# A change to a kernel

A Trainium2 kernel in raw Bass. Each change is traced through the code before it is run; then its result is given, and at the end why.

## The inputs

The reference program's inputs, by name, type and shape:

~~~text
L0_attn_x: float32 [8, 512, 256]
L0_attn_log_A_real: float32 [256, 64]
L0_attn_A_imag: float32 [256, 64]
L0_attn_C_re: float32 [256, 64]
L0_attn_C_im: float32 [256, 64]
L0_attn_log_dt: float32 [256]
L0_attn_D: float32 [256]
L0_attn_ln_w: float32 [256]
L0_attn_ln_b: float32 [256]
L0_ffn_ln_g: float32 [256]
L0_ffn_ln_b: float32 [256]
L0_ffn_rW: float32 [256, 8]
L0_ffn_rb: float32 [8]
L0_ffn_W1: float32 [8, 256, 512]
L0_ffn_b1: float32 [8, 512]
L0_ffn_W2: float32 [8, 512, 256]
L0_ffn_b2: float32 [8, 256]
~~~

## The kernel

This version passes the check below. Parts that the changes do not touch are left out, as marked.

~~~python
import concourse.bass as bass
from concourse import mybir
from concourse.alu_op_type import AluOpType as ALU
F32 = mybir.dt.float32
F32R = mybir.dt.float32r
BF16 = mybir.dt.bfloat16
I32 = mybir.dt.int32
U32 = mybir.dt.uint32
ACT = mybir.ActivationFunctionType
AX = mybir.AxisListType
P = 128
B, T, H, N = 8, 512, 256, 64
E, F = 8, 512
# ... lines 14 to 20 stand in the diff
ROWS = E * REGION
ROUND = 12582912.0
TURN = 6.283185
W = H + 2
TRASH = 2 * B * T
UNROLL = 6
KB = 1024
BASE = 16512
class Seq:
    def __init__(self, eng, sem):
        self.eng, self.sem, self.n = eng, sem, 0
    def inc(self, ins):
        ins.then_inc(self.sem, 1)
        self.n += 1
# ... lines 35 to 41 stand in the diff
        if name not in sems:
            sems[name] = nc.alloc_semaphore(name)
# ... lines 44 to 53 stand in the diff
    o0 = 128 * KB + 64
    zn += [at(f"zn{i}", [P, 4, W], F32, o0 + 4 * (i - 2) * 4 * W) for i in (2, 3)]
    xn = at("xn", [P, 4, H], F32, o0)
    pm = [at(f"pm{i}", [P, 2, 2, H], F32, o0 + (4 + 4 * i) * KB) for i in range(2)]
    ft = at("ft", [P, 2, 2, T], F32, o0 + 12 * KB)
    it = at("it", [P, 2, KT, 2 * P], F32, o0 + 20 * KB)
    yf = [at(f"yf{i}", [P, 2, KT, H], F32, o0 + (28 + 8 * i) * KB) for i in range(2)]
    lag = at("lag", [P, KT, 2 * KT, P], F32, 64 * KB)
    tmp = [at(f"tmp{i}", [P, 2, 2, H], F32, o0 + (44 + 4 * i) * KB) for i in range(2)]
    s_sb = at("s_sb", [P, 2, H], F32, o0 + 52 * KB)
    r = at("r", [P, 4, H], F32, o0 + 54 * KB)
    o = at("o", [P, 4, H], F32, o0 + 58 * KB)
# ... lines 66 to 86 stand in the diff
    sd = at("sd", [P, 4, 4], F32, c0 + 1792)
    eps = at("eps", [P, 2], F32, c0 + 1856)
    rs = at("rs", [P, 4, 8], F32, c0 + 1920)
    gb = at("gb", [P, 2, 2], F32, c0 + 2048)
    rw_sb = at("rw_sb", [P, 2, E], F32, c0 + 2080)
    rb_sb = at("rb_sb", [P, E], F32, c0 + 2144)
    mx = at("mx", [P, 4, 8], F32, c0 + 2176)
    mi = at("mi", [P, 4, 8], U32, c0 + 2304)
    mif = at("mif", [P, 2, 4], F32, c0 + 2432)
    oh = at("oh", [P, 2, 4, E], F32, c0 + 2464)
    mask = at("mask", [P, 4, E], BF16, c0 + 2720)
    msum = at("msum", [P, E], F32, c0 + 2784)
    carry = at("carry", [P, E], F32, c0 + 2816)
    carry_b = at("carry_b", [P, E], BF16, c0 + 2848)
    posf = at("posf", [P, 4, E], F32, c0 + 2880)
    prod = at("prod", [P, 2, 4, E], F32, c0 + 3008)
# ... lines 103 to 138 left out
    cmp_t = at("cmp_t", [P, TILES + 1, E], F32, o0 + 57 * KB)
    cmp_n = at("cmp_n", [P, TILES + 1, E], F32, o0 + 60 * KB)
    tf = at("tf", [P, 3, TILES + 1], F32, o0 + 63 * KB)
    iot = at("iot", [P, 2, TILES + 1], F32, o0 + 65 * KB)
    ya = at("ya", [P, B, 2, 4, H], F32, 0)
    diag = [at(f"diag{i}", [P, 2, 4, P], F32, o0 + (28 + 4 * i) * KB) for i in range(2)]
    acc = at("acc", [P, B, 4, H], F32, 64 * KB)
    psum = nc.alloc_psum_tensor("psum", [P, 8 * 512], F32)
    def bank(n, w=1):
        return psum[:, 512 * n:512 * (n + w)]
    fw = [[bank(2 * i + c).rearrange("p (k h) -> p k h", k=2) for c in range(2)] for i in range(2)]
    iv = [bank(4 + c) for c in range(2)]
    tp = [bank(6), bank(7)]
    tp_last = {B - 2: [bank(2), bank(3)], B - 1: [bank(0), bank(1)]}
    ps_z = [bank(7 * i)[:, 0:256].rearrange("p (k t) -> p k t", k=2) for i in range(2)]
# ... lines 154 to 162 stand in the diff
    def rep(a, parts=P):
        return bass.AP(a.tensor, a.offset, [[0, parts]] + [list(q) for q in a.ap])
    def hn(a):
        return a.rearrange("(t p) n -> p t n", p=P)
# ... lines 167 to 196 left out
    def route(b):
        return tp_last.get(b, tp)
# ... lines 199 to 208 left out
    with nc.Block() as block:
        @block.sync
        def _(sp):
            sp.dma_start(dtv[:, 0, :], ldt.rearrange("(t p) -> p t", p=P),
                         allow_slow_non_contiguous=True).then_inc(sem("in_modes"), 16)
# ... lines 214 to 223 stand in the diff
            sp.dma_start(lwb[:, 1, :], rep(ln_b)).then_inc(sem("in_small"), 16)
            sp.dma_start(gb[:, 0, :], ffn_g.rearrange("(t p) -> p t", p=P),
                         allow_slow_non_contiguous=True).then_inc(sem("in_small"), 16)
            sp.dma_start(gb[:, 1, :], ffn_b.rearrange("(t p) -> p t", p=P),
                         allow_slow_non_contiguous=True).then_inc(sem("in_small"), 16)
# ... lines 229 to 248 stand in the diff
            for e in range(5):
                if e == 4:
                    sp.wait_ge(sem("kf_mm"), 2)
                load_expert(sp, e)
            def store_x1(lo, hi):
                for b in range(lo, hi):
                    sp.wait_ge(sem("x1_ready"), b + 1)
                    sp.dma_start(x1_dram[:, b], xs[b][:, :, :]).then_inc(sem("x1_stored"), 16)
# ... lines 257 to 272 left out
            sp.dma_start(tri[:, :, :], tile_tab[:, 0:E * E].rearrange("p (a b) -> p a b", a=E)).then_inc(sem("in_e"), 16)
            sp.dma_start(iot[:, :, :], tile_tab[:, E * E:TAB].rearrange("p (a b) -> p a b", a=2)).then_inc(sem("in_e"), 16)
# ... lines 275 to 316 left out
        @block.scalar
        def _(act):
            seq = Seq(act, sem("act_seq"))
            def sigma(row, slot):
# ... lines 321 to 323 left out
                nc.scalar.activation(sd[:, slot, :], mv[slot][:, :, 1], ACT.Sqrt, bias=eps[:, slot // 3:slot // 3 + 1],
                                     scale=1.0 + EPS if slot == 3 else 1.0).then_inc(sem(f"sd{slot}"), 1)
            def normalise(new):
                act.wait_ge(sem("st_x"), new.b + 1)
                if not new.first():
                    act.wait_ge(sem("pm_ready"), 2 * new.b)
                for k in range(4):
# ... lines 331 to 386 stand in the diff
                if 2 <= mid.b < 6:
                    act.wait_ge(sem(f"scattered{mid.par}"), 64 * (mid.b - mid.par))
                elif mid.b == 6:
                    act.wait_ge(sem("fwd_mm"), 2 * B)
                for k in range(4):
                    last = nc.scalar.activation(zn[buf(mid.b)][:, k, 0:H], xs[mid.b][:, k],
                                                ACT.Identity, bias=rs[:, 3, 4 + k:5 + k], scale=rs[:, 3, k:k + 1])
                last.then_inc(sem("zn_ready"), 1)
            def split_high(e):
                act.wait_ge(sem(f"in_w{e}"), 32)
                nc.scalar.copy(ws[:, e, 0], w_raw[e][:, :]).then_inc(sem("w_high"), 1)
            def step(n):
                new, inv, cur, mid, tail = (Row(n, k) for k in (2, 0, -1, -2, -LAG))
# ... lines 400 to 403 left out
                if cur.live:
                    act.wait_ge(sem("st_r"), cur.b + 1)
                    for k in range(4):
                        last = nc.scalar.activation(r[:, k], r[:, k], ACT.Identity, bias=rs[:, 2, 4 + k:5 + k],
                                                    scale=rs[:, 2, k:k + 1])
                    last.then_inc(sem("r_norm"), 1)
                if tail.live:
# ... lines 411 to 413 left out
                    for k in range(2):
                        nc.scalar.activation(zt[:, k, :], route(tail.b)[k], ACT.Identity, bias=gb[:, 1, k:k + 1],
                                             scale=gb[:, 0, k:k + 1]).then_inc(sem("zt_ready"), 1)
# ... lines 417 to 420 left out
                if cur.live:
# ... lines 422 to 425 left out
                    for k in range(4):
                        last = nc.scalar.activation(dl[:, k], o[:, k], ACT.Identity, bias=rs[:, 1, 4 + k:5 + k],
                                                    scale=rs[:, 1, k:k + 1])
                    last.then_inc(sem("dl_ready"), 1)
                if inv.live:
                    act.wait_ge(sem("inv_mm"), inv.b + 1)
                    if not inv.first():
                        act.wait_ge(sem("r_ready"), inv.b)
                    nc.scalar.copy(s_sb[:, :, :], iv[1].rearrange("p (j h) -> p j h", j=2)).then_inc(sem("s_copied"), 1)
# ... lines 435 to 438 left out
            for u in range(2):
                act.wait_ge(sem("kf_mm"), u + 1)
                nc.scalar.copy(kf[:, 1, 2 * u:2 * u + 2],
                               bank(6 + u).rearrange("p (k h) -> p k h", k=2)).then_inc(sem(f"kf_ready{u}"), 1)
            steps(step)
            act.wait_ge(sem("pad_set"), 1)
            nc.scalar.activation(rsm[:, 0], stat1[:, :, 1, :], ACT.Sqrt, bias=eps[:, 0:1]).then_inc(sem("rsm_sd"), 1)
            split_high(E - 1)
            act.wait_ge(sem("wsm_sub"), 1)
            nc.scalar.activation(wsm[:, :, :, :], wsm[:, :, :, :], ACT.Exp).then_inc(sem("wsm_exp"), 1)
            def part(i, par, u):
                t, q = i + 2, par
                if live(t):
# ... lines 452 to 454 left out
                    for k in range(2):
                        last = nc.scalar.activation(z_f[:, k], ps_z[q][:, k], ACT.Identity, bias=gb[:, 1, k:k + 1],
                                                    scale=gb[:, 0, k:k + 1])
                    last.then_inc(sem("zf_ready"), 1)
                t, q = i, par
                if live(t):
# ... lines 461 to 463 left out
                    nc.scalar.copy(h_hl[q][:, 0], ps_t[q]).then_inc(sem("h_high"), 1)
# ... lines 465 to 471 left out
            def base(n):
                b = back(n)
                for k in range(4):
                    last = nc.scalar.activation(acc[:, bass.ds(n, 1), k].rearrange("p a h -> p (a h)"),
                                                x1m[:, bass.ds(b, 1), k].rearrange("p a h -> p (a h)"), ACT.Identity,
                                                bias=rsm[:, 1, bass.ds(b, 1), k], scale=rsm[:, 0, bass.ds(b, 1), k])
                last.then_inc(sem("m_base"), 1)
            def close(b, par):
                act.wait_ge(sem("m_var"), b + 1)
                nc.scalar.activation(rm[:, par, 0, :], mvm[par][:, :, 1], ACT.Sqrt, bias=eps[:, 0:1]).then_inc(sem("m_sd"), 1)
                act.wait_ge(sem("m_rs"), b + 1)
                for k in range(4):
                    row = acc[:, bass.ds(b, 1), k].rearrange("p a h -> p (a h)")
                    last = nc.scalar.activation(row, row, ACT.Identity,
                                                bias=rm[:, par, 2, k:k + 1], scale=rm[:, par, 1, k:k + 1])
# ... lines 487 to 505 left out
        @block.vector
        def _(dve):
            seq = Seq(dve, sem("dve_seq"))
            V = nc.vector
            def do(ins, fill=iter(())):
                seq.inc(ins)
                for other in fill:
                    other()
                    break
                seq.wait()
            def stats(src, slot):
                for k in range(4):
                    last = V.bn_stats(st[:, slot, k, :], src(k))
                do(last)
                for k in range(4):
# ... lines 521 to 625 stand in the diff
                if row.first():
                    dve.wait_ge(sem("kf_mm"), u + 1)
                    for k in range(2):
                        last = V.tensor_tensor(kf[:, 0, 2 * u + k], bank(4 + u)[:, k * H:(k + 1) * H], d_rep[:, :], ALU.add)
# ... lines 630 to 638 left out
                ks = slice(2 * u, 2 * u + 2)
# ... lines 640 to 652 left out
            def split_low(e):
                dve.wait_ge(sem("w_high"), e + 1)
                V.tensor_tensor(ws[:, e, 1], w_raw[e][:, :], ws[:, e, 0].bitcast(F32), ALU.subtract).then_inc(sem("w_low"), 1)
# ... lines 656 to 687 left out
            def step(n):
# ... lines 689 to 707 left out
                if cur.live:
# ... lines 709 to 711 left out
                    V.tensor_tensor(r[:, 2:4], c, s_sb[:, :, :], ALU.subtract).then_inc(sem("r_ready"), 1)
                    dve.wait_ge(sem("r_ready"), cur.b + 1)
                    stats(lambda k: r[:, k], 2)
                if new.live and new.b > 1:
                    if new.b == 2:
                        dve.wait_ge(sem("in_x2"), 96)
# ... lines 718 to 742 left out
                if mid.live and n < B and tail.live:
                    dve.wait_ge(sem("x1_ready"), mid.b + 1)
                    fill = [lambda k=k: V.bn_stats(st[:, 3, k, :], xs[mid.b][:, k]) for k in range(4)]
# ... lines 746 to 756 left out
            dve.wait_ge(sem("in_small"), 128)
            seq.inc(V.tensor_scalar(d_rep[:, :], d_rep[:, :], 1.0, None, ALU.add))
            dve.wait_ge(sem("in_x"), 32)
# ... lines 760 to 765 stand in the diff
            do(V.tensor_copy(cnt[:, 0], tp[1][:, 0:E]))
            V.memset(zpad[:, 0:H], 0.0)
            V.memset(zpad[:, H + 1:W], -1.0)
            V.tensor_scalar(zpad[:, H:H + 1], tok[:, 0, 0:1], 1.0 / (4 * B), float(TRASH), ALU.mult, ALU.add)
# ... lines 770 to 773 left out
            do(V.tensor_scalar(cnt[:, 1], cnt[:, 1], ROUND, ROUND, ALU.add, ALU.subtract))
            dve.wait_ge(sem("in_e"), 32)
            do(V.tensor_tensor(tri[:, :, :], tri[:, :, :], cnt[:, 1].unsqueeze(1).to_broadcast([P, E, E]), ALU.mult))
            do(V.tensor_reduce(cnt[:, 2], tri[:, :, :], AX.X, ALU.add))
            NT = TILES + 1
            do(V.tensor_tensor(cmp_t[:, :, :], cnt[:, 2].unsqueeze(1).to_broadcast([P, NT, E]),
                               iot[:, 0].unsqueeze(2).to_broadcast([P, NT, E]), ALU.is_le))
# ... lines 781 to 790 left out
            V.tensor_tensor(wsm[:, :, :, :], mx_all[:, :, :, :], mx_all[:, :, :, 0:1].to_broadcast([P, B, 4, E]),
                            ALU.subtract).then_inc(sem("wsm_sub"), 1)
# ... lines 793 to 809 left out
            def part(i, par, u):
                t, q = i + 2, par
                if live(t):
# ... lines 813 to 823 left out
                    V.tensor_tensor(z_hl[q][:, 1], z_f[:, :, :], z_hl[q][:, 0].bitcast(F32),
                                    ALU.subtract).then_inc(sem("z_split"), 1)
# ... lines 826 to 834 left out
                if live(t):
                    dve.wait_ge(sem("h_high"), t + 1)
                    V.tensor_tensor(h_hl[q][:, 1], ps_t[q], h_hl[q][:, 0].bitcast(F32),
                                    ALU.subtract).then_inc(sem("h_split"), 1)
# ... lines 839 to 864 left out
            def scale(b, par):
                dve.wait_ge(sem("m_sd"), b + 1)
                V.reciprocal(rm[:, par, 1, :], rm[:, par, 0, :]).then_inc(sem("m_inv"), 1)
# ... lines 868 to 875 left out
            for n in range(3):
                mix(n + 1, (n + 1) % 2)
                scale(n, n % 2)
# ... lines 879 to 881 left out
            with dve.Fori(1, B // 2 - 1) as j:
                mix(j * 2 + 2, 0)
                scale(j * 2 + 1, 1)
                add(j * 2)
                mix(j * 2 + 3, 1)
                scale(j * 2 + 2, 0)
                add(j * 2 + 1)
            scale(B - 1, 1)
            add(B - 2)
            add(B - 1)
# ... lines 892 to 915 stand in the diff
                ks = slice(2 * u, 2 * u + 2)
                G.tensor_tensor(yf[par][:, 0, ks], yf[par][:, 0, ks], tmp[u][:, 0],
                                ALU.subtract).then_inc(sem("yf_ready"), 1)
                G.tensor_tensor(yf[par][:, 1, ks], yf[par][:, 1, ks], tmp[u][:, 1],
                                ALU.add).then_inc(sem("yf_ready"), 1)
            def fold(new):
# ... lines 922 to 924 left out
                G.tensor_tensor(pm[new.par][:, 0], xn[:, 0:2], xn[:, 2:4], ALU.add).then_inc(sem("pm_ready"), 1)
                G.tensor_tensor(pm[new.par][:, 1], xn[:, 0:2], xn[:, 2:4], ALU.subtract).then_inc(sem("pm_ready"), 1)
            def split_low(e):
                pool.wait_ge(sem("w_high"), e + 1)
                G.tensor_tensor(ws[:, e, 1], w_raw[e][:, :], ws[:, e, 0].bitcast(F32), ALU.subtract).then_inc(sem("w_low"), 1)
            def step(n):
# ... lines 931 to 937 left out
                if cur.live:
                    pool.wait_ge(sem("dl_ready"), cur.b + 1)
                    G.tensor_tensor(xs[cur.b][:, :, :], xs[cur.b][:, :, :], dl[:, :, :], ALU.add).then_inc(sem("x1_ready"), 1)
# ... lines 941 to 966 left out
            def weights(n, par):
# ... lines 968 to 970 left out
                G.tensor_tensor(diag[par][:, :, :, :], ident[:, :].unsqueeze(1).unsqueeze(1).to_broadcast([P, 2, 4, P]),
                                w.unsqueeze(3).to_broadcast([P, 2, 4, P]), ALU.mult).then_inc(sem("m_diag"), 1)
# ... lines 973 to 979 left out
        @block.tensor
        def _(pe):
            TE = nc.tensor
            for q in range(4):
                if q % 2 == 0:
                    pe.wait_ge(sem("k_quant" if q else "k_ua"), 1)
                for ht in range(2):
                    last = TE.transpose(bank(0, 2)[:, q * H + ht * P:q * H + ht * P + P],
# ... lines 988 to 1000 stand in the diff
                pe.wait_ge(sem("pm_ready"), 2 * row.b + 2)
                if not row.first():
                    pe.wait_ge(sem("mult_done"), n - 1)
                for c in range(2):
                    for k in range(2):
                        kt = 2 * u + k
                        for t in range(2):
# ... lines 1008 to 1031 stand in the diff
                        pe.wait_ge(sem(f"kf_ready{u}"), 2)
                pe.wait_ge(sem("yf_ready"), 4 * row.b + 4)
                if not row.first():
                    pe.wait_ge(sem("r_ready"), row.b)
                for c in range(2):
                    for k in range(KT):
                        last = TE.matmul(iv[c][:, j * H:(j + 1) * H], it[:, c, k, j * P:(j + 1) * P],
                                         yf[row.par][:, c, k], start=k == 0, stop=k == KT - 1)
# ... lines 1040 to 1086 left out
            TE.matmul(tp[1][:, 0:E], upper[:, 1, :], carry_b[:, :], start=True, stop=True).then_inc(sem("cnt_mm"), 1)
# ... lines 1088 to 1132 left out
            def mix(n, par):
# ... lines 1134 to 1138 left out
                for k in range(4):
                    for c in (1, 0):
                        last = TE.matmul(ps_mix[par][:, k * H:(k + 1) * H], diag[par][:, c, k],
                                         ya[:, bass.ds(n, 1), c, k].rearrange("p a h -> p (a h)"),
                                         start=c == 1, stop=c == 0)
                last.then_inc(sem("m_sum"), 1)
            pe.wait_ge(sem("y_ready"), TILES)
            mix(0, 0)
            mix(1, 1)
# ... lines 1148 to 1155 stand in the diff
USES = ("st_x", "st_o", "st_r", "st_x1")
def consts():
    import numpy as np
    t = np.arange(T // 2)
    k = np.arange(T)
    ang = np.pi / 2048 * (((2 * k[None, :] + 1) * (2 * t[:, None] - 511)) % 4096)
    f = np.stack([np.cos(ang), -np.sin(ang)])
    fwd = f.reshape(2, 2, P, T).transpose(2, 0, 1, 3)
    inv = (f / T).transpose(0, 2, 1).reshape(2, KT, P, T // 2).transpose(2, 0, 1, 3)
# ... lines 1165 to 1182 stand in the diff
    import numpy as np
    import concourse.bacc as bacc
    from concourse.bass_utils import run_bass_kernel_spmd
    x = np.asarray(inputs["L0_attn_x"])
    half = [x[:, :T // 2], x[:, :T // 2 - 1:-1]]
    x = np.concatenate([a.reshape(B, 2, P, H) for a in half], 1).transpose(2, 0, 1, 3)
# ... lines 1189 to 1192 left out
    for i, a in enumerate(arrays):
        name = f"in_{i}_dram"
        given[name] = np.ascontiguousarray(a)
        args.append(nc.dram_tensor(name, given[name].shape, mybir.dt.from_np(given[name].dtype), kind="ExternalInput").ap())
    out = nc.dram_tensor("out_dram", (P, B, 4, H), F32, kind="ExternalOutput").ap()
# ... lines 1198 to 1201 left out
~~~

## The check

Each version is built for the chip and then run in the instruction-level simulator with its race detector on. The run must end, and the outputs must be finite and agree with the reference within bounds. A version can fail by a data race, a semaphore race, a deadlock, NaN or inf, wrong values, a read of memory that it has not written, or a refusal by the build. The simulator fills memory that was never written with NaN and refuses most reads of bytes that still belong to an earlier tile. The race detector takes semaphore waits and drains, with what follows from them, as order. Queue order serves between TensorE's matmuls and transposes, except in the row-tile case below; on another engine it does not order a compute instruction's write after an earlier compute instruction's read, whatever the distance. It also counts as data races, when nothing orders them, two engines on one PSUM bank and 32-partition quadrant, reads included; two matmuls from different row tiles of one tiling mode into one bank and quadrant; and two Pool instructions in which different Q7 cores both read or both write the same 16 partitions, the cores being counted from each operand's start partition. A wait on an engine's compute instruction covers its earlier compute instructions. Most reads of SBUF or PSUM bytes last written under another tensor's name are refused, padding included.

## Change 1, to the kernel above

~~~diff
--- before.py
+++ after.py
@@ -14,7 +14,8 @@
 EPS = 1e-5
 KT = T // P
 QN, PN = 32, 16
-SLOTS = QN + 2 * PN
+QH, PH = QN // 2, PN // 2
+GROUP = 4
 REGION = B * T + P
 LAG = 3
 TILES = 2 * B * T // P + E - 1
@@ -35,7 +36,7 @@
     def wait(self):
         self.eng.wait_ge(self.sem, self.n)
 TAB = E * E + 2 * (TILES + 1)
-def program(nc, x, fwd_tab, inv_tab, lag_tab, slot_scale, slot_off, ident_in, upper_in, tile_tab, lar, aim, cre, cim,
+def program(nc, x, fwd_tab, inv_tab, lag_tab, swap_in, phase_in, ident_in, upper_in, tile_tab, lar, aim, cre, cim,
             ldt, d_skip, ln_w, ln_b, ffn_g, ffn_b, r_w, r_b, w1, b1, w2, b2, out, dbg=None):
     sems = {}
     def sem(name):
@@ -44,10 +45,12 @@
         return sems[name]
     def at(name, shape, dt, off):
         return nc.alloc_sbuf_tensor_at(name, shape, dt, offset=BASE + off)
-    v = at("v", [P, SLOTS, H], F32, 0)
-    mag_p = at("mag_p", [P, PN, H], F32, 64 * KB)
+    o0 = 128 * KB + 64
+    vq = at("vq", [P, H, QN], F32, 0)
+    tq = at("tq", [P, QH, H], F32, o0 + 12 * KB)
+    vp = at("vp", [P, PN, H], F32, 32 * KB)
+    mag_p = at("mag_p", [P, PN, H], F32, 48 * KB)
     mag_q = at("mag_q", [P, QN, H], F32, 96 * KB)
-    mag = {QN: mag_p[:, :, :], 0: mag_q[:, 0:PN], PN: mag_q[:, PN:QN]}
     xs = [at(f"xs{b}", [P, 4, H], F32, k * KB) for b, k in enumerate((80, 84, 88, 92, 96, 100, 112, 116))]
     kf = at("kf", [P, 2, KT, H], F32, 104 * KB)
     zn = [at(f"zn{i}", [P, 4, W], F32, 120 * KB + 4 * i * 4 * W) for i in range(2)]
@@ -66,21 +69,23 @@
     dl = at("dl", [P, 4, H], F32, o0 + 62 * KB)
     zt = at("zt", [P, 2, T], F32, o0 + 66 * KB)
     lwb = at("lwb", [P, 2, H], F32, o0 + 70 * KB)
-    k_sb = at("k_sb", [P, 64 * QN], F32, o0 + 44 * KB)
-    kh = at("kh", [P, 2, T], F32, o0 + 54 * KB)
+    turn_p = at("turn_p", [P, PH, H], F32, o0 + 28 * KB)
+    turn_q = at("turn_q", [P, QH, H], F32, o0 + 36 * KB)
+    by_re = at("by_re", [P, PH, H], F32, o0 + 36 * KB)
+    by_im = at("by_im", [P, PH, H], F32, o0 + 44 * KB)
     k_t = at("k_t", [P, KT, H], F32, o0 + 58 * KB)
-    sm = at("sm", [P, 8, 2, N], F32, o0 + 62 * KB)
+    qt = at("qt", [P, 2, H], F32, o0 + 59 * KB)
+    raw = at("raw", [P, 4, 2, N], F32, o0 + 62 * KB)
+    ang = at("ang", [P, 4, 2, N], F32, o0 + 64 * KB)
     quant = at("quant", [P, 4, 2, 2, N], F32, o0 + 66 * KB)
-    sm2 = at("sm2", [P, 14, 2, N], F32, 80 * KB)
-    kr = [at(f"kr{i}", [P, PN, H], F32, k) for i, k in enumerate((80 * KB, o0 + 12 * KB))]
-    qt = at("qt", [P, 4, H], F32, o0 + 0 * KB)
-    raw = at("raw", [P, 4, 2, N], F32, o0 + 4 * KB)
+    sm = at("sm", [P, 14, 2, N], F32, o0 + 52 * KB)
+    swap = at("swap", [P, 3, P], F32, o0 + 2 * KB)
     c0 = o0 + 73 * KB
     ident = at("ident", [P, P], F32, c0)
     upper = at("upper", [P, 2, P], BF16, c0 + 512)
-    upper_f = at("upper_f", [P, 2, P], F32, o0 + 58 * KB)
-    sc = at("sc", [P, SLOTS], F32, c0 + 1024)
-    so = at("so", [P, SLOTS], F32, c0 + 1280)
+    upper_f = at("upper_f", [P, 2, P], F32, o0 + 61 * KB)
+    phase = at("phase", [P, 2], F32, c0 + 1024)
+    rnd = at("rnd", [P, 1], F32, c0 + 1056)
     dtv = at("dtv", [P, 2, 2], F32, c0 + 1536)
     st = at("st", [P, 4, 4, 6], F32, c0 + 5568)
     mv = [at(f"mv{i}", [P, 4, 2], F32, c0 + 1664 + 32 * i) for i in range(4)]
@@ -154,9 +159,14 @@
     ps_h = [bank(1 + i) for i in range(2)]
     ps_t = [bank(3 + i).rearrange("p (k t) -> p k t", k=4) for i in range(2)]
     ps_y = [bank(5 + i)[:, 0:H] for i in range(2)]
+    k_out = [bank(4 * (1 - ht), 4).rearrange("p (g c) -> p g c", g=P // GROUP) for ht in range(2)]
+    def wide_bank(n):
+        return bank(2 + n % 6).rearrange("p (s h) -> p s h", s=2)
+    def k_block(ht, j, to):
+        return (k_t[32 * to:32 * to + 32, :, ht * P:(ht + 1) * P].rearrange("p l (g j) -> p l g j", j=GROUP)[:, :, :, j],
+                k_out[ht][32 * j:32 * j + 32, :, PN * j:PN * j + PN].rearrange("p g (l c) -> p l g c", c=4)[:, :, :, to])
     def w_at(e, c, at_, n):
         return ws[:, bass.ds(e, 1), c, at_:at_ + n].rearrange("p a n -> p (a n)")
-    k_dram = nc.dram_tensor("k_dram", [4, PN, 64 * QN], F32, kind="Internal").ap()
     z_rows = nc.dram_tensor("z_rows", [ROWS, W], F32, kind="Internal").ap()
     y_rows = nc.dram_tensor("y_rows", [TRASH + P, H], F32, kind="Internal").ap()
     x1_dram = nc.dram_tensor("x1_dram", [P, B, 4, H], F32, kind="Internal").ap()
@@ -214,10 +224,10 @@
             sp.dma_start(raw[:, 0], hn(lar)).then_inc(sem("in_modes"), 16)
             sp.dma_start(raw[:, 1], hn(aim)).then_inc(sem("in_modes"), 16)
             sp.dma_start(ident[:, :], ident_in).then_inc(sem("in_modes"), 16)
-            sp.dma_start(so[:, :], slot_off).then_inc(sem("in_slots"), 16)
-            sp.dma_start(sc[:, :], slot_scale).then_inc(sem("in_slots"), 16)
+            sp.dma_start(phase[:, :], phase_in).then_inc(sem("in_modes"), 16)
             sp.dma_start(raw[:, 2], hn(cre)).then_inc(sem("in_coef"), 16)
             sp.dma_start(raw[:, 3], hn(cim)).then_inc(sem("in_coef"), 16)
+            sp.dma_start(swap[:, :, :], swap_in).then_inc(sem("in_swap"), 16)
             sp.dma_start(upper_f[:, :, :], upper_in).then_inc(sem("in_upper"), 16)
             sp.dma_start(d_rep[:, :], rep(d_skip)).then_inc(sem("in_small"), 16)
             sp.dma_start(lwb[:, 0, :], rep(ln_w)).then_inc(sem("in_small"), 16)
@@ -229,20 +239,14 @@
             sp.dma_start(rw_sb[:, :, :], r_w.rearrange("(t p) e -> p t e", p=P)).then_inc(sem("in_small"), 16)
             sp.dma_start(rb_sb[:, :], rep(r_b)).then_inc(sem("in_small"), 16)
             sp.dma_start(tok[:, :, :], tile_tab[:, TAB:].rearrange("p (b k) -> p b k", b=B)).then_inc(sem("in_small"), 16)
-            sp.wait_ge(sem("k_frac0"), 1)
             for b in (0, 1):
                 sp.dma_start(xs[b][:, :, :], x[:, b]).then_inc(sem("in_x"), 16)
-            sp.wait_ge(sem(f"k_frac{PN}"), 1)
-            sp.wait_ge(sem(f"k_frac{QN + PN}"), 1)
+            sp.dma_start(lag[:, :, :, :], lag_tab).then_inc(sem("in_lag"), 16)
+            for b in (2, 3):
+                sp.dma_start(xs[b][:, :, :], x[:, b]).then_inc(sem("in_x2"), 16)
+            sp.wait_ge(sem("k_qf"), 4)
             sp.dma_start(ft[:, :, :, :], fwd_tab).then_inc(sem("in_tab"), 16)
             sp.dma_start(it[:, :, :, :], inv_tab).then_inc(sem("in_tab"), 16)
-            for b in (2, 3):
-                sp.dma_start(xs[b][:, :, :], x[:, b]).then_inc(sem("in_x2"), 16)
-            sp.wait_ge(sem("k_pf"), 2)
-            sp.dma_start(lag[:, :, :, :], lag_tab).then_inc(sem("in_lag"), 16)
-            sp.wait_ge(sem("k_qf"), 2)
-            sp.wait_ge(sem("k_in0"), 32)
-            sp.wait_ge(sem("k_in1"), 32)
             for b in range(4, B):
                 sp.dma_start(xs[b][:, :, :], x[:, b]).then_inc(sem("in_x2"), 16)
             sp.wait_ge(sem("k_mm"), 2)
@@ -331,56 +335,51 @@
                     last = nc.scalar.activation(xn[:, k], xs[new.b][:, k], ACT.Identity, bias=rs[:, 0, 4 + k:5 + k],
                                                 scale=rs[:, 0, k:k + 1])
                 last.then_inc(sem("xn_ready"), 1)
-            act.wait_ge(sem("in_modes"), 64)
+            act.wait_ge(sem("in_modes"), 80)
             nc.scalar.activation(dtv[:, 1, :], dtv[:, 0, :], ACT.Exp)
-            nc.scalar.activation(sm[:, 0], raw[:, 0], ACT.Exp).then_inc(sem("k_exp"), 1)
+            nc.scalar.activation(raw[:, 0], raw[:, 0], ACT.Exp).then_inc(sem("k_exp"), 1)
             act.wait_ge(sem("k_ua"), 1)
-            nc.scalar.activation(sm[:, 1], quant[:, 1, :, 0, :], ACT.Tanh, scale=0.5).then_inc(sem("k_tanh"), 1)
-            act.wait_ge(sem("k_half"), 1)
-            nc.scalar.activation(sm[:, 4:6], sm[:, 2:4], ACT.Sin, scale=TURN).then_inc(sem("k_trig"), 1)
+            nc.scalar.activation(sm[:, 0], quant[:, 1, :, 0, :], ACT.Tanh, scale=0.5).then_inc(sem("k_tanh"), 1)
             act.wait_ge(sem("k_tr"), 1)
-            nc.scalar.copy(qt[:, 0:2], bank(0).rearrange("p (q h) -> p q h", q=2)).then_inc(sem("k_qt"), 1)
+            nc.scalar.copy(qt[:, :, :], bank(0).rearrange("p (q h) -> p q h", q=2)).then_inc(sem("k_qt"), 1)
             act.wait_ge(sem("k_qt"), 1)
-            act.wait_ge(sem("in_slots"), 32)
-            for q in range(QN):
-                last = nc.scalar.activation(v[:, q], qt[:, 0], ACT.Identity, bias=so[:, 0:1], scale=float(q))
-                if q % PN == PN - 1:
-                    last.then_inc(sem("k_turned"), 1)
-            for u, g in enumerate(MAGS):
-                if g == 0:
-                    for q in range(PN):
-                        last = nc.scalar.activation(mag_q[:, q], qt[:, 1], ACT.Exp, scale=float(q))
-                else:
-                    act.wait_ge(sem("k_aq"), 1 + u // 2)
-                    last = nc.scalar.activation(mag[g], mag[g], ACT.Exp)
-                last.then_inc(sem("k_mag"), 1)
-            for g in SINES:
-                act.wait_ge(sem(f"k_frac{g}"), 1)
-                nc.scalar.activation(v[:, g:g + PN], v[:, g:g + PN], ACT.Sin, scale=TURN).then_inc(sem("k_sin"), 1)
+            act.wait_ge(sem("k_ang"), 1)
+            nc.scalar.activation(ang[:, :, :, :], ang[:, :, :, :], ACT.Sin, scale=TURN).then_inc(sem("k_trig"), 1)
+            for i in range(QH):
+                last = nc.scalar.activation(tq[:, i], qt[:, 0], ACT.Identity, bias=phase[:, 0:1], scale=i + 0.5)
+                if i % 8 == 7:
+                    last.then_inc(sem("k_yq"), 1)
+            act.wait_ge(sem("k_yp"), 1)
+            act.wait_ge(sem("one"), 1)
+            nc.scalar.activation(turn_p[:, :, :], vp[:, PH:PN], ACT.Identity, bias=rnd[:, 0:1]).then_inc(sem("k_kp"), 1)
+            for u in range(2):
+                act.wait_ge(sem("k_yq"), u + 1)
+                nc.scalar.activation(turn_q[:, 8 * u:8 * u + 8], tq[:, 8 * u:8 * u + 8], ACT.Identity,
+                                     bias=rnd[:, 0:1]).then_inc(sem("k_kq"), 1)
+            act.wait_ge(sem("k_fp"), 1)
+            nc.scalar.activation(turn_p[:, :, :], vp[:, PH:PN], ACT.Sin, scale=-TURN).then_inc(sem("k_sin_p"), 1)
+            for u in range(2):
+                act.wait_ge(sem("k_fq"), u + 1)
+                qs = slice(8 * u, 8 * u + 8)
+                nc.scalar.activation(tq[:, qs], tq[:, qs], ACT.Sin, scale=-TURN).then_inc(sem("k_sin_q"), 1)
+            for i in range(PN):
+                last = nc.scalar.activation(mag_p[:, i], qt[:, 1], ACT.Exp, scale=float(QN * coarse(i)))
+            last.then_inc(sem("k_mag_p"), 1)
+            for i in range(QN):
+                last = nc.scalar.activation(mag_q[:, i], qt[:, 1], ACT.Exp, scale=float(fine(i)))
+                if i % 8 == 7:
+                    last.then_inc(sem("k_mag_q"), 1)
             act.wait_ge(sem("one"), 1)
             sigma(Row(-2, 2), 0)
             normalise(Row(-2, 2))
-            for ht in range(2):
-                act.wait_ge(sem("k_mm"), ht + 1)
-                for j in (2 * ht, 2 * ht + 1):
-                    nc.scalar.copy(k_sb[32 * j:32 * j + PN, :],
-                                   psum[32 * j:32 * j + PN, 4 * 512:8 * 512]).then_inc(sem("k_evac"), 1)
-                act.wait_ge(sem("k_evac"), 2 * ht + 2)
-                for j in (2 * ht, 2 * ht + 1):
-                    act.dma_start(k_dram[j], k_sb[32 * j:32 * j + PN, :]).then_inc(sem(f"k_out{ht}"), 16)
             sigma(Row(-1, 2), 0)
             normalise(Row(-1, 2))
             for ht in range(2):
-                act.wait_ge(sem(f"k_out{ht}"), 32)
-                for j in (2 * ht, 2 * ht + 1):
-                    act.dma_start(kh[64 * (j % 2):64 * (j % 2) + 64, ht, :].rearrange("h (p q) -> h p q", p=PN),
-                                  k_dram[j].rearrange("p (h q) -> h p q", q=QN)).then_inc(sem(f"k_in{ht}"), 16)
-            act.wait_ge(sem("upper_set"), 1)
-            act.wait_ge(sem("in_small"), 128)
-            for ht in range(2):
-                act.wait_ge(sem("kt_mm"), ht + 1)
-                nc.scalar.copy(k_t[:, :, ht * P:ht * P + P],
-                               tp[ht].rearrange("p (l h) -> p l h", l=KT)).then_inc(sem("kt_evac"), 1)
+                act.wait_ge(sem("k_mm"), ht + 1)
+                for j in (2, 3):
+                    for to in range(4):
+                        last = nc.scalar.copy(*k_block(ht, j, to))
+                last.then_inc(sem("kt_evac"), 1)
             def renormalise(mid):
                 sigma(mid, 3)
                 act.wait_ge(sem("st_x1"), mid.b + 1)
@@ -521,105 +520,94 @@
                     last = V.bn_aggr(mv[slot][:, k, :], st[:, slot, k, :])
                 last.then_inc(sem(f"var{slot}"), 1)
             V.memset(eps[:, 0:1], EPS)
-            V.memset(eps[:, 1:2], EPS * EPS).then_inc(sem("one"), 1)
+            V.memset(eps[:, 1:2], EPS * EPS)
+            V.memset(rnd[:, :], ROUND).then_inc(sem("one"), 1)
             V.memset(carry[:, :], 0.0)
             seq.inc(V.memset(carry_b[:, :], 0.0))
             for e in range(E):
                 V.memset(iota8[:, 0, e:e + 1], float(e))
                 V.memset(iota8[:, 1, e:e + 1], float(e * REGION))
             dve.wait_ge(sem("k_exp"), 1)
+            def twice(a):
+                return a.unsqueeze(1).to_broadcast([P, 2, N])
+            def pair(a):
+                return a.unsqueeze(1).to_broadcast([P, 2, 2, N])
             for ht in range(2):
-                for dup in range(2):
-                    V.tensor_scalar(quant[:, 0, ht, dup], raw[:, 1, ht], dtv[:, 1, ht:ht + 1], 0.15915494309189535,
-                                    ALU.mult, ALU.mult)
-                    last = V.tensor_scalar(quant[:, 1, ht, dup], sm[:, 0, ht], dtv[:, 1, ht:ht + 1], -1.0,
-                                           ALU.mult, ALU.mult)
+                V.tensor_scalar(quant[:, 0, ht], twice(raw[:, 1, ht]), dtv[:, 1, ht:ht + 1], 0.15915494309189535,
+                                ALU.mult, ALU.mult)
+                last = V.tensor_scalar(quant[:, 1, ht], twice(raw[:, 0, ht]), dtv[:, 1, ht:ht + 1], -1.0,
+                                       ALU.mult, ALU.mult)
             last.then_inc(sem("k_ua"), 1)
             dve.wait_ge(sem("k_ua"), 1)
-            do(V.tensor_scalar(sm[:, 2], quant[:, 0, :, 0], 0.5, None, ALU.mult))
-            do(V.tensor_scalar(sm[:, 3], sm[:, 2], 0.25, None, ALU.add))
-            do(V.tensor_scalar(sm2[:, 0:2], sm[:, 2:4], ROUND, ROUND, ALU.add, ALU.subtract))
-            V.tensor_tensor(sm[:, 2:4], sm[:, 2:4], sm2[:, 0:2], ALU.subtract).then_inc(sem("k_half"), 1)
+            theta = quant[:, 0, :, 0]
+            V.tensor_scalar(ang[:, 0], theta, 0.5, 0.25, ALU.mult, ALU.add)
+            V.tensor_scalar(ang[:, 1], theta, 0.5, None, ALU.mult)
+            V.tensor_scalar(ang[:, 2], theta, T / 2.0, 0.25, ALU.mult, ALU.add)
+            do(V.tensor_scalar(ang[:, 3], theta, T / 2.0, None, ALU.mult))
+            do(V.tensor_scalar(sm[:, 10:14], ang[:, :, :, :], ROUND, ROUND, ALU.add, ALU.subtract))
+            V.tensor_tensor(ang[:, :, :, :], ang[:, :, :, :], sm[:, 10:14], ALU.subtract).then_inc(sem("k_ang"), 1)
             dve.wait_ge(sem("k_tanh"), 1)
-            em1, t1, t2, t3 = sm2[:, 2], sm2[:, 3], sm2[:, 4], sm2[:, 5]
-            do(V.tensor_scalar(t1, sm[:, 1], -1.0, 1.0, ALU.mult, ALU.add))
-            do(V.reciprocal(t2, t1))
-            do(V.scalar_tensor_tensor(em1, sm[:, 1], 2.0, t2, ALU.mult, ALU.mult))
-            ea, ai, cr, ci = sm[:, 0], raw[:, 1], raw[:, 2], raw[:, 3]
+            do(V.tensor_scalar(sm[:, 1], sm[:, 0], -1.0, 1.0, ALU.mult, ALU.add))
+            do(V.reciprocal(sm[:, 1], sm[:, 1]))
+            V.scalar_tensor_tensor(sm[:, 2], sm[:, 0], 2.0, sm[:, 1], ALU.mult, ALU.mult)
+            seq.inc(V.tensor_scalar(sm[:, 3], sm[:, 1], 2.0, None, ALU.mult))
+            dve.wait_ge(sem("k_qt"), 1)
+            for j in range(PH):
+                last = V.tensor_scalar(vp[:, PH + j], qt[:, 0], QN * (j + 0.5), phase[:, 0:1], ALU.mult, ALU.add)
+            last.then_inc(sem("k_yp"), 1)
+            dve.wait_ge(sem("in_coef"), 32)
+            V.tensor_tensor(sm[:, 4:6], raw[:, 0:2], raw[:, 0:2], ALU.mult)
+            V.tensor_tensor(sm[:, 6:8], raw[:, 2:4], pair(raw[:, 0]), ALU.mult)
+            do(V.tensor_tensor(sm[:, 8:10], raw[:, 2:4], pair(raw[:, 1]), ALU.mult))
+            V.tensor_tensor(sm[:, 10], sm[:, 4], sm[:, 5], ALU.add)
+            V.tensor_tensor(sm[:, 12], sm[:, 6], sm[:, 9], ALU.subtract)
+            do(V.tensor_tensor(sm[:, 13], sm[:, 8], sm[:, 7], ALU.add))
+            do(V.reciprocal(sm[:, 10], sm[:, 10]))
+            V.scalar_tensor_tensor(sm[:, 12:14], sm[:, 12:14], -2.0, pair(sm[:, 10]), ALU.mult, ALU.mult)
             dve.wait_ge(sem("k_trig"), 1)
-            sn, cs = sm[:, 4], sm[:, 5]
-            ere, eim, nre, nim = sm2[:, 6], sm2[:, 7], sm2[:, 8], sm2[:, 9]
-            do(V.tensor_tensor(t1, sn, sn, ALU.mult))
-            do(V.tensor_scalar(t2, t1, -2.0, 1.0, ALU.mult, ALU.add))
-            do(V.tensor_tensor(t2, em1, t2, ALU.mult))
-            do(V.scalar_tensor_tensor(ere, t1, -2.0, t2, ALU.mult, ALU.add))
-            do(V.tensor_tensor(t3, sn, cs, ALU.mult))
-            do(V.scalar_tensor_tensor(t1, em1, 1.0, t3, ALU.add, ALU.mult))
-            do(V.tensor_scalar(eim, t1, 2.0, None, ALU.mult))
-            dve.wait_ge(sem("in_coef"), 32)
-            do(V.tensor_tensor(t1, cr, ere, ALU.mult))
-            do(V.tensor_tensor(t2, ci, eim, ALU.mult))
-            do(V.tensor_tensor(nre, t1, t2, ALU.subtract))
-            do(V.tensor_tensor(t1, cr, eim, ALU.mult))
-            do(V.tensor_tensor(t2, ci, ere, ALU.mult))
-            do(V.tensor_tensor(nim, t1, t2, ALU.add))
-            do(V.tensor_tensor(t1, ea, ea, ALU.mult))
-            do(V.tensor_tensor(t2, ai, ai, ALU.mult))
-            do(V.tensor_tensor(t1, t1, t2, ALU.add))
-            do(V.reciprocal(t3, t1))
-            do(V.tensor_tensor(t1, nim, ai, ALU.mult))
-            do(V.tensor_tensor(t2, nre, ea, ALU.mult))
-            do(V.tensor_tensor(t1, t1, t2, ALU.subtract))
-            for dup in range(2):
-                do(V.scalar_tensor_tensor(quant[:, 2, :, dup], t1, 2.0, t3, ALU.mult, ALU.mult))
-            do(V.tensor_tensor(t1, nim, ea, ALU.mult))
-            do(V.tensor_tensor(t2, nre, ai, ALU.mult))
-            do(V.tensor_tensor(t1, t1, t2, ALU.add))
-            for dup in range(2):
-                last = V.scalar_tensor_tensor(quant[:, 3, :, dup], t1, -2.0, t3, ALU.mult, ALU.mult)
-            last.then_inc(sem("k_quant"), 1)
-            G1, G2 = QN, QN + PN
-            dve.wait_ge(sem("k_qt"), 1)
-            dve.wait_ge(sem("in_slots"), 32)
-            def turns(g):
-                for p in range(PN):
-                    last = V.tensor_scalar(v[:, g + p], qt[:, 0], float(QN * p), so[:, g:g + 1], ALU.mult, ALU.add)
-                do(last)
-            def whole(g, i):
-                V.tensor_scalar(kr[i][:, :, :], v[:, g:g + PN], ROUND, ROUND, ALU.add,
-                                ALU.subtract).then_inc(sem(f"k_round{g}"), 1)
-            def fraction(g, i):
-                dve.wait_ge(sem(f"k_round{g}"), 1)
-                V.tensor_tensor(v[:, g:g + PN], v[:, g:g + PN], kr[i][:, :, :], ALU.subtract).then_inc(sem(f"k_frac{g}"), 1)
-            def wide(q, hs=slice(0, H)):
-                return qt[:, q, hs].unsqueeze(1).to_broadcast([P, PN, hs.stop - hs.start])
-            turns(G2)
-            whole(G2, 1)
-            turns(G1)
-            whole(G1, 0)
-            fraction(G1, 0)
+            do(V.tensor_tensor(sm[:, 2:4], sm[:, 2:4], ang[:, 0:2], ALU.mult))
+            V.tensor_tensor(sm[:, 4:6], sm[:, 2:4], pair(ang[:, 2]), ALU.mult)
+            do(V.tensor_tensor(sm[:, 6:8], sm[:, 2:4], pair(ang[:, 3]), ALU.mult))
+            V.tensor_tensor(sm[:, 8], sm[:, 4], sm[:, 7], ALU.subtract)
+            do(V.tensor_tensor(sm[:, 9], sm[:, 6], sm[:, 5], ALU.add))
+            V.tensor_tensor(sm[:, 2:4], sm[:, 8:10], pair(sm[:, 12]), ALU.mult)
+            do(V.tensor_tensor(sm[:, 4:6], sm[:, 8:10], pair(sm[:, 13]), ALU.mult))
+            def both(a):
+                return a.unsqueeze(2).to_broadcast([P, 2, 2, N])
+            V.tensor_tensor(quant[:, 2], both(sm[:, 2]), both(sm[:, 5]), ALU.subtract)
+            V.tensor_tensor(quant[:, 3], both(sm[:, 4]), both(sm[:, 3]), ALU.add).then_inc(sem("k_quant"), 1)
+            dve.wait_ge(sem("k_kp"), 1)
+            V.scalar_tensor_tensor(vp[:, PH:PN], turn_p[:, :, :], ROUND, vp[:, PH:PN], ALU.subtract,
+                                   ALU.subtract).then_inc(sem("k_fp"), 1)
+            for u in range(2):
+                dve.wait_ge(sem("k_kq"), u + 1)
+                qs = slice(8 * u, 8 * u + 8)
+                V.scalar_tensor_tensor(tq[:, qs], turn_q[:, qs], ROUND, tq[:, qs], ALU.subtract,
+                                       ALU.subtract).then_inc(sem("k_fq"), 1)
+            dve.wait_ge(sem("k_fq"), 2)
+            dve.wait_ge(sem("k_sin_p"), 1)
             dve.wait_ge(sem("k_tr"), 2)
-            V.tensor_copy(qt[:, 2:4], bank(1).rearrange("p (q h) -> p q h", q=2)).then_inc(sem("k_qt"), 1)
-            dve.wait_ge(sem("k_frac%d" % G1), 1)
-            dve.wait_ge(sem("k_turned"), 1)
-            whole(0, 0)
-            fraction(0, 0)
-            dve.wait_ge(sem("k_frac%d" % G2), 1)
-            dve.wait_ge(sem("k_turned"), 2)
-            whole(PN, 1)
-            fraction(PN, 1)
-            dve.wait_ge(sem("k_qt"), 2)
-            dve.wait_ge(sem("k_sin"), SINES.index(G1) + 1)
-            do(V.tensor_tensor(v[:, G1:G2], v[:, G1:G2], wide(2), ALU.mult))
-            dve.wait_ge(sem("k_sin"), SINES.index(0) + 1)
-            dve.wait_ge(sem("k_mag"), MAGS.index(0) + 1)
-            V.tensor_tensor(v[:, 0:PN], v[:, 0:PN], mag[0], ALU.mult)
-            dve.wait_ge(sem("k_g2"), 1)
-            do(V.tensor_tensor(v[:, G1:G2], v[:, G1:G2], v[:, G2:SLOTS], ALU.add))
-            dve.wait_ge(sem("k_mag"), MAGS.index(G1) + 1)
-            for ht in range(2):
-                hs = slice(ht * P, ht * P + P)
-                V.tensor_tensor(v[:, G1:G2, hs], v[:, G1:G2, hs], mag_p[:, :, hs], ALU.mult).then_inc(sem("k_pf"), 1)
+            for u in range(PH // 2):
+                for c, into in enumerate((by_re, by_im)):
+                    V.tensor_tensor(into[:, 2 * u:2 * u + 2], turn_p[:, 2 * u:2 * u + 2],
+                                    bank(1)[:, c * H:(c + 1) * H].unsqueeze(1).to_broadcast([P, 2, H]),
+                                    ALU.mult).then_inc(sem("k_by"), 1)
+            dve.wait_ge(sem("k_mag_p"), 1)
+            for n in range(PN // 2):
+                dve.wait_ge(sem("k_w"), n + 1)
+                at_ = 2 * (n // 2) + PH * (n % 2)
+                V.tensor_tensor(vp[:, at_:at_ + 2], mag_p[:, at_:at_ + 2], wide_bank(n), ALU.mult).then_inc(sem("k_pf"), 1)
+            dve.wait_ge(sem("k_sin_q"), 2)
+            for u in range(4):
+                dve.wait_ge(sem("k_mag_q"), u + 1)
+                qs = slice(8 * u, 8 * u + 8)
+                into = vq[:, :, qs].rearrange("p h q -> p q h")
+                wave = tq[:, 8 * (u % 2):8 * (u % 2) + 8]
+                if u < 2:
+                    V.scalar_tensor_tensor(into, wave, phase[:, 1:2], mag_q[:, qs], ALU.mult,
+                                           ALU.mult).then_inc(sem("k_qf"), 1)
+                else:
+                    V.tensor_tensor(into, wave, mag_q[:, qs], ALU.mult).then_inc(sem("k_qf"), 1)
             dve.wait_ge(sem("in_upper"), 16)
             V.tensor_copy(upper[:, :, :], upper_f[:, :, :]).then_inc(sem("upper_set"), 1)
             def mult(row, u):
@@ -760,6 +748,12 @@
             for n in (-2, -1):
                 stats(lambda k: xs[n + 2][:, k], 0)
                 scales(Row(n, 2))
+            for ht in range(2):
+                dve.wait_ge(sem("k_mm"), ht + 1)
+                for j in (0, 1):
+                    for to in range(4):
+                        last = V.tensor_copy(*k_block(ht, j, to))
+                last.then_inc(sem("kt_evac"), 1)
             steps(step)
             dve.wait_ge(sem("zn_ready"), B)
             dve.wait_ge(sem("cnt_mm"), 1)
@@ -892,24 +886,6 @@
         @block.gpsimd
         def _(pool):
             G = nc.gpsimd
-            G2 = QN + PN
-            pool.wait_ge(sem("k_qt"), 1)
-            pool.wait_ge(sem("in_slots"), 32)
-            for g in (QN, PN):
-                G.tensor_tensor(mag[g], qt[:, 1].unsqueeze(1).to_broadcast([P, PN, H]),
-                                sc[:, g:g + PN].unsqueeze(2).to_broadcast([P, PN, H]), ALU.mult).then_inc(sem("k_aq"), 1)
-            pool.wait_ge(sem(f"k_round{G2}"), 1)
-            G.tensor_tensor(v[:, G2:SLOTS], v[:, G2:SLOTS], kr[1][:, :, :],
-                            ALU.subtract).then_inc(sem(f"k_frac{G2}"), 1)
-            pool.wait_ge(sem("k_sin"), SINES.index(G2) + 1)
-            pool.wait_ge(sem("k_qt"), 2)
-            G.tensor_tensor(v[:, G2:SLOTS], v[:, G2:SLOTS], qt[:, 3].unsqueeze(1).to_broadcast([P, PN, H]),
-                            ALU.mult).then_inc(sem("k_g2"), 1)
-            pool.wait_ge(sem("k_sin"), SINES.index(PN) + 1)
-            pool.wait_ge(sem("k_mag"), MAGS.index(PN) + 1)
-            for ht in range(2):
-                hs = slice(ht * P, ht * P + P)
-                G.tensor_tensor(v[:, PN:QN, hs], v[:, PN:QN, hs], mag_q[:, PN:QN, hs], ALU.mult).then_inc(sem("k_qf"), 1)
             def combine(row, u):
                 n, par = row.b * 2 + u, row.par
                 pool.wait_ge(sem("mult_done"), n + 1)
@@ -988,13 +964,22 @@
                                         quant[:, q, ht].rearrange("p d n -> p (d n)"), ident[:, :])
                 if q % 2:
                     last.then_inc(sem("k_tr"), 1)
+            pe.wait_ge(sem("in_swap"), 16)
+            for n in range(PN // 2):
+                u, plus = n // 2, n % 2
+                pe.wait_ge(sem("k_by"), 2 * u + 2)
+                if n >= 6:
+                    pe.wait_ge(sem("k_pf"), n - 5)
+                TE.matmul(wide_bank(n), swap[:, 0] if plus else ident[:, :], by_re[:, 2 * u:2 * u + 2], start=True, stop=False)
+                TE.matmul(wide_bank(n), swap[:, 1 + plus], by_im[:, 2 * u:2 * u + 2], start=False,
+                          stop=True).then_inc(sem("k_w"), 1)
+            pe.wait_ge(sem("k_pf"), PN // 2)
+            pe.wait_ge(sem("k_qf"), 4)
             for ht in range(2):
-                pe.wait_ge(sem("k_pf"), ht + 1)
-                pe.wait_ge(sem("k_qf"), ht + 1)
-                for hh in range(P):
-                    j, i = 2 * ht + hh // 64, hh % 64
-                    last = TE.matmul(psum[32 * j:32 * j + PN, 2048 + i * QN:2048 + (i + 1) * QN],
-                                     v[:, QN:QN + PN, ht * P + hh], v[:, 0:QN, ht * P + hh], start=True, stop=True)
+                for g in range(P // GROUP):
+                    hs = slice(ht * P + g * GROUP, ht * P + (g + 1) * GROUP)
+                    last = TE.matmul(k_out[ht][:, g], vq[:, hs, :].rearrange("p j q -> p (j q)"),
+                                     vp[:, :, hs].rearrange("p s j -> p j s"), start=True, stop=True)
                 last.then_inc(sem("k_mm"), 1)
             def fwd(row, u):
                 n = row.b * 2 + u
@@ -1008,24 +993,19 @@
                             last = TE.matmul(fw[u][c][:, k], ft[:, c, t, kt * P:(kt + 1) * P], pm[row.par][:, c, t],
                                              start=t == 0, stop=t == 1)
                 last.then_inc(sem("fwd_mm"), 1)
+            pe.wait_ge(sem("in_lag"), 16)
+            for ht in range(2):
+                pe.wait_ge(sem("kt_evac"), 2 * (ht + 1))
+                for u in range(2):
+                    for g in (2 * u, 2 * u + 1, KT + 2 * u, KT + 2 * u + 1):
+                        for l in range(KT):
+                            last = TE.matmul(bank(4, 4)[:, g * H + ht * P:g * H + ht * P + P], lag[:, l, g, :],
+                                             k_t[:, l, ht * P:ht * P + P], start=l == 0, stop=l == KT - 1)
+                    if ht:
+                        last.then_inc(sem("kf_mm"), 1)
             pe.wait_ge(sem("in_tab"), 32)
             fwd(Row(-1, 1), 0)
             fwd(Row(-1, 1), 1)
-            pe.wait_ge(sem("k_evac"), 4)
-            for ht in range(2):
-                pe.wait_ge(sem(f"k_in{ht}"), 32)
-                for l in range(KT):
-                    last = TE.transpose(tp[ht][:, l * P:(l + 1) * P], kh[:, ht, l * P:(l + 1) * P], ident[:, :])
-                last.then_inc(sem("kt_mm"), 1)
-            pe.wait_ge(sem("in_lag"), 16)
-            pe.wait_ge(sem("kt_evac"), 2)
-            for u, ht in ((0, 0), (0, 1), (1, 0), (1, 1)):
-                for g in (2 * u, 2 * u + 1, KT + 2 * u, KT + 2 * u + 1):
-                    for l in range(KT):
-                        last = TE.matmul(bank(4, 4)[:, g * H + ht * P:g * H + ht * P + P], lag[:, l, g, :],
-                                         k_t[:, l, ht * P:ht * P + P], start=l == 0, stop=l == KT - 1)
-                if ht:
-                    last.then_inc(sem("kf_mm"), 1)
             def inverse(row, j):
                 if row.first():
                     for u in range(2):
@@ -1148,8 +1128,10 @@
             with pe.Fori(1, B // 2) as j:
                 mix(j * 2, 0)
                 mix(j * 2 + 1, 1)
-MAGS = (QN, 0, PN)
-SINES = (QN + PN, QN, 0, PN)
+def fine(i):
+    return QH - 1 - i if i < QH else i
+def coarse(i):
+    return PH - 1 - i if i < PH else i
 HIGH = {3: (0,), 4: (1,), 5: (2,), 6: (3,), 7: (4,), 9: (5,), 10: (6,)}
 LOW = {9: (0,), 10: (1,), B + LAG: (4, 5, 6, 7)}
 LOW_POOL = {B + LAG: (2, 3)}
@@ -1165,18 +1147,16 @@
     l = np.arange(T)
     a2 = np.pi / 1024 * (((2 * k[None, :] + 1) * l[:, None]) % 2048)
     g = np.stack([np.cos(a2), -np.sin(a2)])
-    lag = g.reshape(2, KT, P, KT, P).transpose(2, 1, 0, 3, 4).reshape(P, KT, 2 * KT, P)
-    s = np.concatenate([np.arange(QN), QN * np.arange(PN), QN * np.arange(PN)])
-    scale = np.broadcast_to(s, (P, SLOTS))
-    off = np.zeros((P, SLOTS))
-    off[:N, :QN], off[N:, :QN] = .25, 0
-    off[:N, QN:QN + PN], off[N:, QN:QN + PN] = .25, .5
-    off[:N, QN + PN:], off[N:, QN + PN:] = .5, .75
+    rows = np.array([QN * coarse(i // QN) + fine(i % QN) for i in range(T)])
+    lag = g[:, rows].reshape(2, KT, P, KT, P).transpose(2, 1, 0, 3, 4).reshape(P, KT, 2 * KT, P)
+    phase = np.stack([np.repeat([.25, 0], N), np.repeat([1, -1], N)], 1)
+    z, one = np.zeros((N, N)), np.eye(N)
+    swap = np.stack([np.block([[one, z], [z, -one]]), np.block([[z, -one], [one, z]]), np.block([[z, -one], [-one, z]])], 1)
     up = np.stack([np.triu(np.ones((P, P)), 1), np.ones((P, P))], 1)
     nt = TILES + 1
     tile = np.concatenate([np.tile(np.concatenate([np.tril(np.ones((E, E))).ravel(), np.arange(nt), P * np.arange(nt)]),
                                    (P, 1)), np.arange(P * B * 4).reshape(P, B * 4)], 1)
-    return [np.ascontiguousarray(a, dtype=np.float32) for a in (fwd, inv, lag, scale, off, np.eye(P), up, tile)]
+    return [np.ascontiguousarray(a, dtype=np.float32) for a in (fwd, inv, lag, swap, phase, np.eye(P), up, tile)]
 _INS = ["log_A_real", "A_imag", "C_re", "C_im", "log_dt", "D", "ln_w", "ln_b"]
 _FFN = ["ln_g", "ln_b", "rW", "rb", "W1", "b1", "W2", "b2"]
 def kernel(**inputs):
~~~

### Trace

1. The hunks in order.
- Constants: `SLOTS` goes; `QH, PH = 16, 8` and `GROUP = 4` come.
- `program` takes `swap_in, phase_in` for the slot tables.
- SBUF: `vq` 0–32 KB, `vp` 32–48, `mag_p` 48–64, `mag_q` 96–128; from o0, `tq` 12–28, `turn_p` 28–36, `turn_q` 36–52 with `by_re`/`by_im` over it, `sm` 52–59, `qt` 59–61, `upper_f` 61–62, `swap` 2–3.5; `phase` and `rnd` near c0.
- PSUM: `k_out` (banks 4–7 for ht 0, 0–3 for ht 1), `wide_bank` (2–7), `k_block`; `k_dram` goes.
- SP: `phase`, `swap` loads; x and `lag` loads earlier; tables after `k_qf` 4.
- ACT: new setup chain; evacuates half of the kernel into `k_t`.
- DVE: new setup chain; evacuates the other half.
- Pool: setup removed.
- PE: swap matmuls, grouped kernel matmuls, lag matmuls before `fwd`.
- Host: `fine`, `coarse`, permuted `lag`, `phase`, `swap`.

2. Early loads. `lag` is 4·8·128·4 = 16 KB at 64–80 KB; the new setup tensors leave that range alone. `xs[0..3]` take 80–96 KB, below `mag_q`. `xs[4..7]` lie under `mag_q` and load after `sp.wait_ge(sem("k_qf"), 4)`, when DVE has read all of it. `ft` and `it` lie on `tq` and follow the same wait. Closed.

3. DVE coefficient chain. Is a same-engine read unguarded? `sm[:, 2]` and `sm[:, 3]` are not waited for at once, but the later `do(...)` calls cover them before `do(V.tensor_tensor(sm[:, 2:4], ...))`. `sm[:, 12:14]` is covered by that same `do` before use. `sm[:, 10]` is rewritten only after a `do` later than the `k_ang` subtraction that read it. The broadcasts fit: `pair` gives [P,2,2,N], and `both` gives [P,2,2,N] for `quant[:, 2]`. Closed.

4. Phases. Fine index i below 16 stands for f = 15-i, so f-15.5 = -(i+0.5), and `phase[:, 1:2]` flips the sine rows for u < 2. The coarse centre is 32(c-7.5); the sum is l-255.5. The coefficient turned by T/2 = 256, together with the half-angle form of e^z-1, supplies the remaining 255.5. For plus, `swap[:, 0]` = diag(1,-1) and `swap[:, 2]` give (cr·cos-ci·sin, -(cr·sin+ci·cos)). For minus, the transpose of `swap[:, 1]` gives (ci·sin, -ci·cos), as needed. The arithmetic holds.

5. ACT and DVE handshakes. ACT: `k_yq`, wait `k_yp`, `k_kp`, `k_kq` twice, wait `k_fp`. DVE: `k_yp`, wait `k_trig` (earlier on ACT), `k_quant`, wait `k_kp`, `k_fp`, wait `k_kq`, `k_fq`. PE's second transposes need only `k_quant`. No cycle appears. ACT's rewrite of `turn_p` follows `k_fp`; DVE's `by_*` over `turn_q` follows its own `dve.wait_ge(sem("k_fq"), 2)`. `rnd` is set by the memset that raises `one`, which ACT awaits before use.

6. Swap matmuls. n = 0..5 use banks 2..7; n = 6 reuses bank 2 after `k_pf` 1, n = 7 bank 3 after `k_pf` 2. Each output is 2·256 = 512 columns, one bank. DVE takes one PSUM tensor input per instruction, which the Trainium skill's PSUM page requires. `xn` overlays `swap`, but DVE has waited for `k_w` 8 before it can raise `st_x`, on which `normalise` waits. Closed.

7. Kernel matmuls. The stationary operand has 4·32 = 128 columns, the moving one 4·16 = 64; 32 groups of 64 fill four banks. PE waits for `k_pf` 8 and `k_qf` 4, so every wide bank has been read. Bank 0 was read by ACT under `k_qt`, bank 1 by DVE before `k_pf`. In `k_block`, row 128l+32·to+q receives s = 4l+to and fine q, matching `rows`. ACT reads quadrants 2 and 3, DVE 0 and 1, so the two readers do not collide. Closed.

8. `k_t` over `upper_f`: its l = 3 row is o0+61..62 KB, and ACT's `upper_set` wait is removed. Does the write still follow DVE's copy? ACT passes `normalise(Row(-1, 2))`, which waits for `st_x` 2, raised after that copy on DVE; DVE itself passes the waits inside `stats`. ACT's lost `in_small` wait is covered the same way, since DVE waits for 128 before those stats. Closed.

9. Evacuation count. ACT: `for ht in range(2)`, `act.wait_ge(sem("k_mm"), ht + 1)`, eight copies, `last.then_inc(sem("kt_evac"), 1)`. DVE has the same loop with j in (0, 1) and the same semaphore. PE: `pe.wait_ge(sem("kt_evac"), 2 * (ht + 1))`. For ht = 0 the value 2 should mean ACT's first plus DVE's first. Is DVE's second held until ACT's first? It needs only `k_mm` 2. PE raises `k_mm` 2 in the preceding loop without waiting on `kt_evac`. Nor does ACT's second wait for DVE's first copies. So 2 can be DVE 0 with DVE 1, ACT 0 with ACT 1, or one of each.

10. Could timing rule out the other pairs? DVE starts its copies right after raising `st_x` for the second row, whereas ACT must first normalise that row with four activations over H. DVE running ahead is therefore plausible, and no wait bounds the lead to one half. The wait for 4 at ht = 1 is complete, but it comes after the lag matmuls of ht = 0.

11. Consequence at ht = 0. PE reads `k_t[:, l, 0:128]` over all partitions, including columns that ACT's j = 2, 3 copies write, and overwrites banks 4–7 while ACT may still read them. The lost order would also show as data races on `k_t` and those banks; its cause is the count of 2 that different increments can meet.

12. Remaining places. Lag output for ht = 1 uses other columns and no sum is open across the halves. `kf_mm` rises once per u, banks 4 and 6 first, then 5 and 7, matching the readers. `fwd` writes banks 0–3 after `kt_evac` 4, which does cover both engines' second halves. Closed.

13. Weighing. Memory, arithmetic and handshakes of the new setup hold on the printed lines. The one fault is the shared `kt_evac`: two unordered engines raise it, and an intermediate value of it is awaited. The ambiguity exists on every schedule and lies in PE's wait for 2, the one that fails to order the accesses behind it. The forecast is a semaphore race there, with a data race on `k_t` or banks 4–7 as the next likeliest report.

Verdict before the run: it fails with a semaphore race (chance of passing: 14 in 100).

### Result

The version failed with a semaphore race.

~~~text
SemaphoreRace: DVE (I-1643) increments semaphore 172:kt_evac from 2 to 3 and is not ordered after PE (I-3916)'s wait for it >= 2, which can be met by Activation (I-655) (incremented it to 2) and also by this update: on hardware the wait may pass after either.
~~~

## Why change 1 failed

Another version passed the same check. Against the failing version:

~~~diff
--- before.py
+++ after.py
@@ -54,7 +54,6 @@
     xs = [at(f"xs{b}", [P, 4, H], F32, k * KB) for b, k in enumerate((80, 84, 88, 92, 96, 100, 112, 116))]
     kf = at("kf", [P, 2, KT, H], F32, 104 * KB)
     zn = [at(f"zn{i}", [P, 4, W], F32, 120 * KB + 4 * i * 4 * W) for i in range(2)]
-    o0 = 128 * KB + 64
     zn += [at(f"zn{i}", [P, 4, W], F32, o0 + 4 * (i - 2) * 4 * W) for i in (2, 3)]
     xn = at("xn", [P, 4, H], F32, o0)
     pm = [at(f"pm{i}", [P, 2, 2, H], F32, o0 + (4 + 4 * i) * KB) for i in range(2)]
@@ -379,7 +378,7 @@
                 for j in (2, 3):
                     for to in range(4):
                         last = nc.scalar.copy(*k_block(ht, j, to))
-                last.then_inc(sem("kt_evac"), 1)
+                last.then_inc(sem("kt_act"), 1)
             def renormalise(mid):
                 sigma(mid, 3)
                 act.wait_ge(sem("st_x1"), mid.b + 1)
@@ -753,7 +752,7 @@
                 for j in (0, 1):
                     for to in range(4):
                         last = V.tensor_copy(*k_block(ht, j, to))
-                last.then_inc(sem("kt_evac"), 1)
+                last.then_inc(sem("kt_dve"), 1)
             steps(step)
             dve.wait_ge(sem("zn_ready"), B)
             dve.wait_ge(sem("cnt_mm"), 1)
@@ -995,7 +994,8 @@
                 last.then_inc(sem("fwd_mm"), 1)
             pe.wait_ge(sem("in_lag"), 16)
             for ht in range(2):
-                pe.wait_ge(sem("kt_evac"), 2 * (ht + 1))
+                pe.wait_ge(sem("kt_dve"), ht + 1)
+                pe.wait_ge(sem("kt_act"), ht + 1)
                 for u in range(2):
                     for g in (2 * u, 2 * u + 1, KT + 2 * u, KT + 2 * u + 1):
                         for l in range(KT):
~~~

ACT and DVE each run `for ht in range(2)` over their half of the copies into `k_t`, and each ends a half with `last.then_inc(sem("kt_evac"), 1)`. PE waits for `2 * (ht + 1)`, so at ht = 0 the value 2 is meant as one increment from each engine. Nothing holds DVE's second increment until ACT's first: it needs only `k_mm` 2, which PE raises before any wait on `kt_evac`.

In the run, Activation (I-655) brought the count to 2 and DVE (I-1643) then took it from 2 to 3, unordered after PE (I-3916)'s wait. With ACT slower, DVE's two increments alone would make 2. The check counts a semaphore race as a failure: an increment that is ordered neither after a wait nor after the increments which that wait counts must not be able to meet it in place of another.

The repair gives `kt_dve` and `kt_act` one producer each, and PE waits for `ht + 1` on both. Each value then names one half of one engine, which is a cure. The removed `o0` line only repeated the assignment that change 1 had put further up, so its removal is inert. In the old kernel ACT alone raised `kt_evac`.

A chip could be harmed too: PE could read `k_t[:, l, 0:128]` before ACT's copies land and overwrite banks 4–7 under ACT's reads (not run). The Trainium skill's overview says engines synchronise only through semaphores.

The trace in hindsight. Step 9 decided it: two engines raise `kt_evac`, the awaited value 2 has several makings, and DVE's second increment needs only `k_mm` 2. The message names that wait and an unordered DVE increment that can meet it; it does not say which half that increment ends.



Steps 6, 8 and 10 rest on where DVE raises `st_x`, which stands in left-out lines. The pass of the repaired version shows no fault in the simulator in the setup of steps 2 to 8, whose lines it keeps apart from the repeated `o0`. The data race of step 11 is a consequence and was not reported; the passing version orders both engines' first halves before the lag matmuls, so it does not have it.

To carry over. When work that one engine did is split between two engines that keep raising one semaphore, check for each awaited intermediate value whether one engine's later increment can stand in for the other's earlier one. If nothing holds that increment back, the count does not say whose half is done.
